# A change to a kernel

A Trainium2 kernel in Tile. Each change is traced through the code before it is run; then its result is given, and at the end why.

## The kernel

This version passes the check below. Parts that the changes do not touch are left out, as marked.

~~~python
from contextlib import ExitStack
import concourse.bass as bass
import concourse.tile as tile
from concourse import mybir
from concourse._compat import with_exitstack
from concourse.masks import make_identity
F32 = mybir.dt.float32
I32 = mybir.dt.int32
AF = mybir.ActivationFunctionType
ALU = mybir.AluOpType
AX = mybir.AxisListType
PSUM = bass.MemoryType.PSUM
DRAM = bass.MemoryType.DRAM
P = 128
SUB = 4
# ... lines 16 to 22 left out
EARLY = 4
# ... lines 24 to 49 left out
):
    nc = tc.nc
    N, D = x.shape
    NET = src.shape[1]
    KB = D // P
    NP = router_t.shape[1]
    NE = b2.shape[0]
    HID = w1.shape[1]
    F = HID // NE
    NF = -(-HID // P)
    fsz = [min(P, HID - f * P) for f in range(NF)]
    NBASE = -(-((NE - 2) * F) // P)
    chunks = []
    base = 0
# ... lines 64 to 68 left out
    NCH = len(chunks)
    def tokens(t, c):
        b, r = chunks[c]
        return t[b : b + r * SUB, :].rearrange("(p s) d -> p s d", s=SUB)
    const = ctx.enter_context(tc.tile_pool(name="const", bufs=1))
    small = ctx.enter_context(tc.tile_pool(name="small", bufs=4))
    dram = ctx.enter_context(tc.tile_pool(name="dram", bufs=1, space=DRAM))
# ... lines 76 to 79 left out
    ones = const.tile([P, 1], F32, name="ones")
# ... lines 81 to 84 left out
    nc.gpsimd.iota(iota_w, pattern=[[1, WIN - 1]], base=0, channel_multiplier=0,
                   allow_small_or_imprecise_dtypes=True)
    until = const.tile([P, P], F32, name="until")
    nc.gpsimd.memset(until, 1.0)
    nc.gpsimd.affine_select(until, until, pattern=[[1, P]], compare_op=ALU.is_ge, fill=0.0,
                            base=0, channel_multiplier=-1)
    from_last = const.tile([P, P], F32, name="from_last")
    nc.gpsimd.memset(from_last, 1.0)
    nc.gpsimd.affine_select(from_last, from_last, pattern=[[0, P]], compare_op=ALU.is_ge, fill=0.0,
                            base=1 - P, channel_multiplier=1)
    node = const.tile([P, NCH, SUB], F32, name="node")
    nc.gpsimd.iota(node, pattern=[[P * SUB, NCH], [1, SUB]], base=0, channel_multiplier=SUB,
                   allow_small_or_imprecise_dtypes=True)
    earlier = const.tile([P, P], F32, name="earlier")
    nc.gpsimd.memset(earlier, 1.0)
    nc.gpsimd.affine_select(earlier, earlier, pattern=[[-1, P]], compare_op=ALU.is_gt,
                            fill=0.0, base=0, channel_multiplier=1)
    spare = const.tile([P, 1], F32, name="spare")
    nc.gpsimd.iota(spare, pattern=[[0, 1]], base=N, channel_multiplier=1,
                   allow_small_or_imprecise_dtypes=True)
# ... lines 105 to 109 left out
    stats2 = const.tile([P, NCH, SUB, 2], F32, name="stats2")
# ... lines 111 to 113 left out
    z_d = [dram.tile([r, SUB, D], F32, name=f"z_d{c}") for c, (_, r) in enumerate(chunks)]
    x1_d = [dram.tile([r, SUB, D], F32, name=f"x1_d{c}") for c, (_, r) in enumerate(chunks)]
# ... lines 116 to 131 left out
    def normalize(o, t, r, mv, pool=0):
        for s in range(SUB):
            (nc.vector if s < SUB - pool else nc.gpsimd).tensor_scalar(
                o[:r, s, :], t[:r, s, :], mv[:r, s, 0:1], mv[:r, s, 1:2],
                op0=ALU.subtract, op1=ALU.mult)
    def transposed(o, t, r, psum, tag):
        for kb in range(KB):
            pt = psum.tile([P, SUB * P], F32, name="pt", tag=tag)
            for s in range(SUB):
                nc.tensor.transpose(pt[:, s * r : (s + 1) * r], t[:r, s, kb * P : (kb + 1) * P],
                                    ident[:r, :r])
            (nc.scalar.copy if kb % 2 else nc.vector.tensor_copy)(
                o[:, kb, : SUB * r], pt[:, : SUB * r])
    def times(po, t, s, r, w):
        for kb in range(KB):
            nc.tensor.matmul(po[:r, :], t[:, kb, s * r : (s + 1) * r], w[:, kb, :],
                             start=kb == 0, stop=kb == KB - 1)
    with ExitStack() as ph:
        ep = ph.enter_context(tc.tile_pool(name="edge", bufs=1))
        ew = ph.enter_context(tc.tile_pool(name="edge_w", bufs=3))
        wp = ph.enter_context(tc.tile_pool(name="b_w", bufs=1))
# ... lines 153 to 155 left out
        xp = keys_ctx.enter_context(tc.tile_pool(name="b_xn", bufs=EARLY, side="right"))
        b_io = keys_ctx.enter_context(tc.tile_pool(name="b_io", bufs=2, side="right"))
        psum_e = ph.enter_context(tc.tile_pool(name="edge_ps", bufs=2, space=PSUM))
        psum = ph.enter_context(tc.tile_pool(name="b_ps", bufs=6, space=PSUM))
        norm_ctx = ph.enter_context(ExitStack())
        tmp = norm_ctx.enter_context(tc.tile_pool(name="edge_t", bufs=1))
        a_io = norm_ctx.enter_context(tc.tile_pool(name="a_io", bufs=4))
        normal = []
        def normal_rows(n):
            for c in range(len(normal), min(len(normal) + n, NCH)):
                r = chunks[c][1]
                xt = (xp if c < EARLY else a_io).tile([P, SUB, D], F32, name="xn")
                nc.sync.dma_start(xt[:r], tokens(x, c))
                mv = small.tile([P, SUB, 2], F32, name="mv")
                row_stats(xt, r, mv)
                normalize(xt, xt, r, mv, 2)
                nc.scalar.dma_start(tokens(xn_d, c), xt[:r])
                normal.append(xt)
# ... lines 174 to 178 left out
        wq = wp.tile([P, KB, D], F32, name="wq")
        G = wp.tile([P, KB, D], F32, name="G")
# ... lines 181 to 188 left out
        def place_edges():
            nc.sync.dma_start(src_sb, src)
            nc.sync.dma_start(w_sb, edge_w)
            dst_sb = tmp.tile([P, NET], I32, name="dst_sb", tag="whole")
            nc.sync.dma_start(dst_sb, dst)
            row_sb = tmp.tile([P, NW * BATCH], I32, name="row_sb")
            nc.sync.dma_start(row_sb[:, :NET], dst[0:1, :].to_broadcast([P, NET]))
# ... lines 196 to 199 left out
            nc.vector.tensor_tensor(gap, bases[:, 1:], bases[:, :NW], ALU.subtract)
            nc.vector.tensor_copy(place, dst_sb)
            def by_window_of(t, per_window, o, op):
                full = NET // BATCH
                nc.vector.tensor_tensor(
                    o[:, : full * BATCH].rearrange("p (w j) -> p w j", j=BATCH),
                    t[:, : full * BATCH].rearrange("p (w j) -> p w j", j=BATCH),
                    per_window[:, :full, None].to_broadcast([P, full, BATCH]), op)
                if full < NW:
                    nc.vector.tensor_tensor(
                        o[:, full * BATCH :], t[:, full * BATCH :],
                        per_window[:, full : full + 1].to_broadcast([P, NET - full * BATCH]), op)
            by_window_of(place, bases, place, ALU.subtract)
            by_window_of(place, gap, on_w, ALU.is_equal)
            nc.vector.tensor_tensor(on_w, on_w, w_sb, ALU.mult)
            nc.vector.memset(jump[:, 0:1], 1.0)
            nc.vector.tensor_scalar(jump[:, 1:], gap[:, : NW - 1], -1.0, float(WIN), op0=ALU.mult, op1=ALU.add)
            good = tmp.tile([P, NET], F32, name="good", tag="whole")
            by_window_of(place, gap, good, ALU.is_le)
            nc.vector.scalar_tensor_tensor(good, place, 0.0, good, op0=ALU.is_ge, op1=ALU.mult)
            nc.vector.scalar_tensor_tensor(good, place, float(WIN - 1), good, op0=ALU.is_lt, op1=ALU.mult,
                                           accum_out=count[:, 0:1])
            nc.vector.tensor_scalar(good[:, :NW], gap, 0.0, None, op0=ALU.is_ge)
            nc.vector.scalar_tensor_tensor(good[:, : NW - 1], gap[:, : NW - 1], float(WIN), good[:, : NW - 1],
                                           op0=ALU.is_lt, op1=ALU.mult, accum_out=count[:, 1:2])
        ALL_GOOD = P * (NET + NW - 1)
        def find_rows(c):
            at = ew.tile([P, SUB], F32, name="at")
            for s in range(SUB):
                past = ew.tile([P, NW], F32, name="past", bufs=1)
                nc.vector.scalar_tensor_tensor(past, bases[:, :NW], node[:, c, s : s + 1], jump,
                                               op0=ALU.is_le, op1=ALU.mult, accum_out=at[:, s : s + 1])
            nc.vector.tensor_tensor(at, at, node[:, c], ALU.add)
            nc.vector.tensor_scalar(row_of[:, c], at, float(ZERO_ROW), None, op0=ALU.min)
        pools = {}
        def edges(i):
# ... lines 236 to 238 left out
            for j in range(BATCH):
                for h in range(GROUP):
                    k = h * BATCH + j
                    if k < n:
                        m[k] = pools["m"].tile([P, D], F32, name="msg")
                        nc.gpsimd.indirect_dma_start(
                            out=m[k], out_offset=None, in_=xn_d,
                            in_offset=bass.IndirectOffsetOnAxis(ap=src_sb[:, t0 + k : t0 + k + 1], axis=0))
# ... lines 247 to 249 left out
            nc.vector.tensor_tensor(
                sel[:, :n, 1:], iota_w[:, None, :].to_broadcast([P, n, WIN - 1]),
                place[:, t0 : t0 + n, None].to_broadcast([P, n, WIN - 1]), ALU.is_equal)
            nc.vector.tensor_tensor(
                sel[:, :n, 1:], sel[:, :n, 1:],
                w_sb[:, t0 : t0 + n, None].to_broadcast([P, n, WIN - 1]), ALU.mult)
            nc.vector.tensor_copy(sel[:, :n, 0:1], on_w[:, t0 : t0 + n, None])
            pm = psum_e.tile([P, D], F32, name="pm")
            for j in range(BATCH):
                for h in range(GROUP):
                    k = h * BATCH + j
                    if k < n or j == 0:
                        nc.tensor.matmul(pm[h * WIN : (h + 1) * WIN, :], sel[:, k, :], m[k] if k < n else m[0],
                                         start=j == 0, stop=j == BATCH - 1 or k >= n - 1, skip_group_check=True)
            part = ew.tile([P, D], F32, name="part")
            nc.scalar.copy(part, pm)
# ... lines 266 to 269 left out
        def next_nodes():
            pn = psum.tile([P, NJ], F32, name="pnext", tag="ps")
# ... lines 272 to 277 left out
        def carry_loads(b):
            r = min(P, NW - b * P)
            on = ew.tile([P, D], F32, name="on", bufs=1)
            nc.scalar.dma_start(on[:r], by_window[b * P : b * P + r, 0, :])
            own = ew.tile([P, D], F32, name="own", bufs=1)
            nc.scalar.dma_start(own[:r], by_window[b * P + 1 : b * P + 1 + r, 1, :])
            held["loads"] = on, own
        def carry(b):
            r = min(P, NW - b * P)
            on, own = held.pop("loads")
            to = bases[:, b * P + 1 : b * P + 1 + r]
            same = ew.tile([P, P], F32, name="same", bufs=1)
            nc.vector.scalar_tensor_tensor(same[:r, :r], to[:r], nexts[:r, b : b + 1], until[:r, :r],
                                           op0=ALU.is_equal, op1=ALU.mult)
            if b:
                same0 = ew.tile([P, P], F32, name="same0", bufs=1)
                nc.vector.scalar_tensor_tensor(same0[:, :r], to, bases[:, b * P : b * P + 1], from_last[:, :r],
                                               op0=ALU.is_equal, op1=ALU.mult)
            pt = psum.tile([P, D], F32, name="pcarry", tag="ps")
            nc.tensor.matmul(pt[:r], same[:r, :r], on[:r], start=True, stop=not b)
            if b:
                nc.tensor.matmul(pt[:r], same0[:, :r], held["total"], start=False, stop=True)
            if b < NJ - 1:
                held["total"] = ew.tile([P, D], F32, name="total", bufs=2)
                nc.scalar.copy(held["total"], pt)
            nc.vector.tensor_tensor(own[:r], own[:r], pt[:r], ALU.add)
# ... lines 304 to 306 left out
        TOTAL = PRODUCT * KB * ((NCH - EARLY) * 2 * KB + (NCH - LAST) * 2 * SUB)
# ... lines 308 to 317 left out
        def work(us):
            done[1] += us
            if not pools:
                normal_rows(int(done[1] / EARLY_TOTAL * (NCH + 1)) + 2 - len(normal))
                return
            edges_to(min(NQ, int(NQ * done[1] / TOTAL)))
        in_order = ph.enter_context(ExitStack())
        in_order.enter_context(tc.manual_schedule(engines={mybir.EngineType.PE}))
# ... lines 326 to 328 left out
        def context():
            ready = to_sum[:1]
            if to_turn:
                xn, r, cb, kt, fade = to_turn.pop()
                pt = psum.tile([P, SUB, P], F32, name="pkt", tag="ps")
                for s in range(SUB):
                    nc.tensor.transpose(pt[:r, s, :], kt[:, s * r : (s + 1) * r], ident)
                ktok = b_io.tile([P, SUB, P], F32, name="ktok")
                (nc.vector.tensor_copy if cb % 2 else nc.scalar.copy)(ktok[:r], pt[:r])
                to_sum.append((xn, r, cb, ktok, fade))
            for xn, r, cb, ktok, fade in ready:
                to_sum.pop(0)
                pc = psum.tile([P, D], F32, name="pc", tag="ps")
                for s in range(SUB):
                    nc.tensor.matmul(pc, ktok[:r, s, :], xn[:r, s, :],
# ... lines 344 to 346 left out
                else:
                    nc.vector.scalar_tensor_tensor(G[:, cb, :], G[:, cb, :], fade, pc,
                                                   op0=ALU.mult, op1=ALU.add)
                work(SUB * PRODUCT)
        for c, (_, r) in enumerate(chunks):
            n = SUB * r
            if c == EARLY:
                normal_rows(NCH)
                place_edges()
                next_nodes()
                norm_ctx.close()
                done[1] = 0.0
                pools["m"] = ph.enter_context(tc.tile_pool(name="edge_m", bufs=4 * GROUP * BATCH,
                                                           reuse_waits="tile"))
# ... lines 361 to 363 left out
            if c < EARLY:
                xn = normal[c]
            else:
                xn = xp.tile([P, SUB, D], F32, name="xn")
                nc.sync.dma_start(xn[:r], tokens(xn_d, c))
            xnT = b_io.tile([P, KB, SUB * P], F32, name="xnT")
            transposed(xnT, xn, r, psum, "ps")
            nc.scalar.dma_start(xnT_d[c], xnT[:, :, :n])
            context()
            last, neg_max = neg_max, small.tile([P, KB], F32, name="neg_max")
            for cb in range(KB):
                pk = psum.tile([P, SUB * P], F32, name="pk", tag="ps")
                for kb in range(KB):
                    nc.tensor.matmul(pk[:, :n], wk[:, kb, cb * P : (cb + 1) * P], xnT[:, kb, :n],
                                     start=kb == 0, stop=kb == KB - 1)
                nm = neg_max[:, cb : cb + 1]
                nc.vector.tensor_reduce(nm, pk[:, :n], axis=AX.X, op=ALU.max, negate=True)
                if last is not None:
                    nc.vector.tensor_tensor(nm, nm, last[:, cb : cb + 1], ALU.min)
                kt = b_io.tile([P, SUB * P], F32, name="kt")
                rs = small.tile([P, 1], F32, name="rs")
                nc.scalar.activation(kt[:, :n], pk[:, :n], AF.Exp, bias=nm, accum_out=rs)
                fade = None
                if last is None:
                    nc.vector.tensor_copy(ksum[:, cb : cb + 1], rs)
                else:
                    fade = small.tile([P, 1], F32, name="fade", bufs=6)
                    nc.scalar.activation(fade, last[:, cb : cb + 1], AF.Exp, bias=nm, scale=-1.0)
                    nc.vector.scalar_tensor_tensor(ksum[:, cb : cb + 1], ksum[:, cb : cb + 1], fade,
                                                   rs, op0=ALU.mult, op1=ALU.add)
                work(KB * PRODUCT)
                context()
                to_turn.append((xn, r, cb, kt, fade))
# ... lines 397 to 402 left out
        keys_ctx.close()
        with ExitStack() as pb:
            tmp = pb.enter_context(tc.tile_pool(name="c_tmp", bufs=1, side="right", reuse_waits="tile"))
            rk = small.tile([P, KB], F32, name="rk")
            nc.vector.reciprocal(rk, ksum)
            GT = tmp.tile([P, KB, D], F32, name="GT")
            transposed(GT, G, P, psum, "ps")
# ... lines 410 to 412 left out
            for cb in range(KB):
                pc = psum.tile([P, P], F32, name="pctx", tag="ps")
                for kb in range(KB):
                    nc.tensor.matmul(pc, GT[:, kb, cb * P : (cb + 1) * P],
                                     wv[:, kb, cb * P : (cb + 1) * P],
                                     start=kb == 0, stop=kb == KB - 1)
                for b in (0, HEAD):
                    blk = slice(b, b + HEAD)
                    nc.vector.tensor_scalar(heads[blk, cb, blk], pc[blk, blk],
                                            rk[blk, cb : cb + 1], QSCALE, op0=ALU.mult, op1=ALU.mult)
                edges_to(done[0] + 1)
                pt = psum.tile([P, P], F32, name="pht", tag="ps")
                nc.tensor.transpose(pt, heads[:, cb, :], ident)
                headsT = small.tile([P, P], F32, name="headsT", bufs=2)
                nc.vector.tensor_copy(headsT, pt)
                pm = psum.tile([P, D], F32, name="pmix", tag="ps")
                nc.tensor.matmul(pm, headsT, wo[:, cb, :], start=True, stop=True)
                nc.scalar.copy(mix[:, cb, :], pm)
        kv_ctx.close()
        with ExitStack() as pb:
            io = pb.enter_context(tc.tile_pool(name="c_io", bufs=2, side="right", reuse_waits="tile"))
            def queries(c, r, before_last):
                n = SUB * r
                xnT = io.tile([P, KB, SUB * P], F32, name="xnT")
                nc.sync.dma_start(xnT[:, :, :n], xnT_d[c])
                qt = io.tile([P, SUB, D], F32, name="qt")
                for s in range(SUB):
                    if s == SUB - 1:
                        before_last()
                    pq = psum.tile([P, D], F32, name="pq", tag="ps")
                    times(pq, xnT, s, r, wq)
# ... lines 444 to 446 left out
                    nc.vector.tensor_reduce(nm[:r], pq[:r, :].rearrange("p (h e) -> p h e", e=HEAD),
                                            axis=AX.X, op=ALU.max, negate=True)
                    nc.vector.tensor_tensor(q3, pq[:r, :].rearrange("p (h e) -> p h e", e=HEAD),
                                            nm[:r, :, None].to_broadcast([r, D // HEAD, HEAD]), ALU.add)
                    nc.scalar.activation(qt[:r, s, :], qt[:r, s, :], AF.Exp)
                    qs = small.tile([P, D // HEAD], F32, name="qs")
                    nc.vector.tensor_reduce(qs[:r], q3, axis=AX.X, op=ALU.add)
                    nc.vector.reciprocal(qs[:r], qs[:r])
                    nc.vector.tensor_tensor(q3, q3, qs[:r, :, None].to_broadcast([r, D // HEAD, HEAD]),
                                            ALU.mult)
                return qt
            def turned(c, r, qt):
                xt = io.tile([P, SUB, D], F32, name="xt")
                nc.sync.dma_start(xt[:r], tokens(x, c))
                qT = io.tile([P, KB, SUB * P], F32, name="qT", bufs=1)
                transposed(qT, qt, r, psum, "ps")
                return c, r, qT, xt
            def mixed(c, r, qT, xt):
                ot = io.tile([P, SUB, D], F32, name="ot")
                for s in range(SUB):
                    po = psum.tile([P, D], F32, name="po", tag="ps")
                    times(po, qT, s, r, mix)
                    work(KB * PRODUCT)
                    nc.scalar.copy(ot[:r, s, :], po[:r, :])
                mv = small.tile([P, SUB, 2], F32, name="mv")
                row_stats(ot, r, mv)
                for s in range(SUB):
                    nc.vector.scalar_tensor_tensor(ot[:r, s, :], ot[:r, s, :], mv[:r, s, 0:1],
                                                   gamma_b[:r], op0=ALU.subtract, op1=ALU.mult)
                    nc.vector.scalar_tensor_tensor(ot[:r, s, :], ot[:r, s, :], mv[:r, s, 1:2],
                                                   xt[:r, s, :], op0=ALU.mult, op1=ALU.add)
                nc.sync.dma_start(y_d[c], ot[:r])
            late = []
            for c, (_, r) in enumerate(chunks):
                qt = queries(c, r, lambda: late.append(turned(*late.pop())) if late else None)
                if late:
                    mixed(*late.pop())
                late.append((c, r, qt))
            mixed(*turned(*late.pop()))
            edges_to(NQ)
            carry_loads(NJ - 1)
            carry(NJ - 1)
        in_order.close()
        with ExitStack() as pb:
            fp = pb.enter_context(tc.tile_pool(name="far", bufs=1))
            n_good = fp.tile([P, 1], F32, name="n_good")
            nc.vector.tensor_reduce(n_good, count, axis=AX.X, op=ALU.add)
            pn = psum.tile([1, 1], F32, name="pn", tag="ps")
            nc.tensor.matmul(pn, n_good, ones, start=True, stop=True)
            n_far = fp.tile([1, 1], I32, name="n_far")
            nc.vector.tensor_scalar(n_far, pn, -1.0, float(ALL_GOOD), op0=ALU.mult, op1=ALU.add)
            any_far = nc.values_load(n_far[0:1, 0:1], min_val=0, max_val=ALL_GOOD)
            with tc.If(any_far > 0):
                view = part_d[:far_rows, :].rearrange("(b p) d -> p b d", p=P)
                for b in range(0, far_rows // P, 8):
                    nc.sync.dma_start(view[:, b : b + 8, :], zero[:, None, :].to_broadcast([P, 8, D]))
                nc.vector.tensor_copy(row_of, node)
                dst_sb = fp.tile([P, NET], I32, name="dst_far")
                nc.sync.dma_start(dst_sb, dst)
                with tc.For_i(0, NET) as t:
                    cs = fp.tile([P, 1], I32, name="cs")
                    nc.vector.tensor_copy(cs, src_sb[:, bass.ds(t, 1)])
                    cd = fp.tile([P, 1], F32, name="cd")
                    nc.vector.tensor_copy(cd, dst_sb[:, bass.ds(t, 1)])
                    cw = fp.tile([P, 1], F32, name="cw")
                    nc.vector.tensor_copy(cw, w_sb[:, bass.ds(t, 1)])
                    m = fp.tile([P, D], F32, name="m_far")
                    nc.gpsimd.indirect_dma_start(
                        out=m, out_offset=None, in_=xn_d,
                        in_offset=bass.IndirectOffsetOnAxis(ap=cs, axis=0))
                    pd = psum.tile([P, P], F32, name="pd", tag="ps")
                    nc.tensor.transpose(pd, cd.to_broadcast([P, P]), ident)
                    sel = fp.tile([P, P], F32, name="sel_far")
                    nc.vector.tensor_scalar(sel, pd, cd, cw, op0=ALU.is_equal, op1=ALU.mult)
                    before = fp.tile([P, P], F32, name="before")
                    seen = fp.tile([P, 1], F32, name="seen")
                    nc.vector.scalar_tensor_tensor(before, pd, cd, earlier, op0=ALU.is_equal,
                                                   op1=ALU.mult, accum_out=seen)
                    off = fp.tile([P, 1], F32, name="off")
                    nc.vector.tensor_scalar(off, cd, spare, None, op0=ALU.subtract)
                    nc.vector.scalar_tensor_tensor(off, seen, 0.0, off, op0=ALU.is_equal, op1=ALU.mult)
                    to_far = fp.tile([P, 1], I32, name="to_far")
                    nc.vector.tensor_scalar(to_far, off, spare, None, op0=ALU.add)
                    pm = psum.tile([P, D], F32, name="pm_far", tag="ps")
                    nc.tensor.matmul(pm, sel, m, start=True, stop=True)
                    part = fp.tile([P, D], F32, name="part_far")
                    nc.vector.tensor_copy(part, pm)
# ... lines 534 to 557 stand in the diff
                nc.gpsimd.indirect_dma_start(
                    out=at[:r, s, :], out_offset=None, in_=part_d,
                    in_offset=bass.IndirectOffsetOnAxis(ap=row_of[:r, c, s : s + 1], axis=0))
            yt = io.tile([P, SUB, D], F32, name="yt")
            nc.sync.dma_start(yt[:r], y_d[c])
            aT = io.tile([P, KB, SUB * P], F32, name="aT")
            transposed(aT, at, r, psum, "pt")
            gt = io.tile([P, SUB, D], F32, name="gt")
            for s in range(SUB):
# ... lines 567 to 588 stand in the diff
        for j, part in enumerate(parts):
            nc.gpsimd.memset(pw[:, j, i : i + 1], part / 6)
# ... lines 591 to 707 stand in the diff
    import concourse.bacc as bacc
    from concourse.bass_utils import run_bass_kernel_spmd
    def by_tile(a):
        return a.reshape(-1, P).T
    hidden = L0_ffn_b1.size
    whole = hidden // P * P
    b1 = L0_ffn_b1.reshape(-1)
    given = {
        "x": x,
        "src": by_tile(src),
        "dst": by_tile(dst),
        "edge_w": by_tile(edge_weight),
        "gnn_w": L0_gnn_W,
        "gnn_bias": L0_gnn_bias.reshape(1, -1),
        "w_qkv_t": L0_mix_w_qkv.T,
        "w_out_t": L0_mix_w_out.T,
        "gamma": L0_mix_gamma.reshape(1, -1),
        "router_t": L0_ffn_router_w.T,
        "w1": L0_ffn_W1.transpose(1, 0, 2).reshape(-1, hidden),
        "b1_a": by_tile(b1[:whole]),
        "b1_b": b1[whole:].reshape(-1, 1),
        "w2": L0_ffn_W2.reshape(hidden, -1),
        "b2": L0_ffn_b2,
    }
    nc = bacc.Bacc("TRN2", target_bir_lowering=False, num_devices=1)
    arrays, args = {}, []
    for name, a in given.items():
        a = np.ascontiguousarray(a)
        arrays[f"in_{name}"] = a
        args.append(nc.dram_tensor(f"in_{name}", a.shape, mybir.dt.from_np(a.dtype), kind="ExternalInput").ap())
    args.append(nc.dram_tensor("out_x", x.shape, F32, kind="ExternalOutput").ap())
    with tile.TileContext(nc) as tc:
        gps_layer_kernel(tc, *args)
    r = run_bass_kernel_spmd(nc, [arrays], core_ids=[0])
    return r.results[0]["out_x"]
~~~

## The check

Each version is built for the chip and then run in the instruction-level simulator with its race detector on. The run must end, and the outputs must be finite and agree with the reference within bounds. A version can fail by a data race, a semaphore race, a deadlock, NaN or inf, wrong values, a read of memory that it has not written, or a refusal by the build. The simulator fills memory that was never written with NaN and refuses most reads of bytes that still belong to an earlier tile. Tile gives a tile its slot at its first write; tiles of one tag take their slots in the order in which the code first writes them, while other ready work may be reordered; a deadlock over slots is found when the kernel is built. The race detector takes semaphore waits and drains, with what follows from them, as order. Queue order serves between TensorE's matmuls and transposes, except in the row-tile case below; on another engine it does not order a compute instruction's write after an earlier compute instruction's read, whatever the distance. It also counts as data races, when nothing orders them, two engines on one PSUM bank and 32-partition quadrant, reads included; two matmuls from different row tiles of one tiling mode into one bank and quadrant; and two Pool instructions in which different Q7 cores both read or both write the same 16 partitions, the cores being counted from each operand's start partition. A wait on an engine's compute instruction covers its earlier compute instructions. Most reads of SBUF or PSUM bytes last written under another tensor's name are refused, padding included.

## Change 1, to the kernel above

~~~diff
--- before.py
+++ after.py
@@ -534,24 +534,44 @@
                     nc.gpsimd.indirect_dma_start(
                         out=part_d, out_offset=bass.IndirectOffsetOnAxis(ap=to_far, axis=0),
                         in_=part, in_offset=None, compute_op=ALU.add)
+    PAIRS = NBASE // 2
+    PLAIN = range(2 * PAIRS, NBASE)
+    HALF = 2 * P
+    KH, DH = KB // 2, D // 2
+    assert KB % 2 == 0 and NF - NBASE <= PAIRS and all(fsz[f] == P for f in range(NBASE))
     wp = ctx.enter_context(tc.tile_pool(name="f_w", bufs=1))
-    w1_sb = wp.tile([P, KB, HID], F32, name="w1_sb")
-    w2_sb = wp.tile([P, NF, D], F32, name="w2_sb")
+    w1_sb = wp.tile([P, KB, NBASE * P], F32, name="w1_sb")
+    w2_sb = wp.tile([P, NBASE, D], F32, name="w2_sb")
+    w1_sum = wp.tile([P, 4, KH, PAIRS * P], F32, name="w1_sum")
+    w2_sum = wp.tile([P, 4, PAIRS, DH], F32, name="w2_sum")
     b1_sb = wp.tile([P, NF], F32, name="b1_sb")
     b2_sb = wp.tile([NE, D], F32, name="b2_sb")
+    b2_b = wp.tile([P, D], F32, name="b2_b")
     rw_sb = wp.tile([P, KB, NP], F32, name="rw_sb")
-    wg = wp.tile([P, KB, D], F32, name="wg")
-    nc.sync.dma_start(wg, gnn_w.rearrange("(k p) d -> p k d", p=P))
     nc.scalar.dma_start(rw_sb, router_t.rearrange("(k p) d -> p k d", p=P))
     nc.scalar.dma_start(b1_sb[:, : NF - 1], b1_a)
     nc.scalar.dma_start(b1_sb[: fsz[-1], NF - 1 :], b1_b)
     nc.scalar.dma_start(b2_sb, b2)
-    psum_m = ctx.enter_context(tc.tile_pool(name="m_ps", bufs=1, space=PSUM))
-    xsum = wp.tile([P, SUB, D], F32, name="xsum")
-    nc.gpsimd.memset(xsum, 0.0)
+    def sums_of(o, a11, a12, a21, a22):
+        nc.vector.tensor_tensor(o[0], a21, a22, ALU.add)
+        nc.vector.tensor_tensor(o[2], a11, a21, ALU.subtract)
+        nc.vector.tensor_tensor(o[1], o[0], a11, ALU.subtract)
+        nc.vector.tensor_tensor(o[3], a12, o[1], ALU.subtract)
+    def sums_for(o, b11, b12, b21, b22):
+        nc.vector.tensor_tensor(o[0], b12, b11, ALU.subtract)
+        nc.vector.tensor_tensor(o[2], b22, b12, ALU.subtract)
+        nc.vector.tensor_tensor(o[1], b22, o[0], ALU.subtract)
+        nc.vector.tensor_tensor(o[3], b21, o[1], ALU.subtract)
+    psum_r = ctx.enter_context(tc.tile_pool(name="r_ps", bufs=1, space=PSUM))
+    pmean = psum_r.tile([1, D], F32, name="pmean")
     with ExitStack() as ph:
-        io = ph.enter_context(tc.tile_pool(name="d_io", bufs=2))
-        psum = ph.enter_context(tc.tile_pool(name="d_ps", bufs=3, space=PSUM))
+        dp = ph.enter_context(tc.tile_pool(name="d_w", bufs=1, side="right", reuse_waits="tile"))
+        wg = dp.tile([P, KB, D], F32, name="wg")
+        nc.sync.dma_start(wg, gnn_w.rearrange("(k p) d -> p k d", p=P))
+        xsum = dp.tile([P, SUB, D], F32, name="xsum")
+        nc.gpsimd.memset(xsum, 0.0)
+        io = ph.enter_context(tc.tile_pool(name="d_io", bufs=2, side="right", reuse_waits="tile"))
+        psum = ph.enter_context(tc.tile_pool(name="d_ps", bufs=3, space=PSUM, reuse_waits="tile"))
         for c, (_, r) in enumerate(chunks):
             at = io.tile([P, SUB, D], F32, name="at")
             for s in range(SUB):
@@ -567,22 +587,26 @@
                 po = psum.tile([P, D], F32, name="po")
                 times(po, aT, s, r, wg)
                 nc.vector.tensor_tensor(gt[:r, s, :], po[:r, :], bias_b[:r], ALU.add)
-            nc.vector.scalar_tensor_tensor(yt[:r], gt[:r], 0.0, yt[:r], op0=ALU.max, op1=ALU.add)
+                if c == NCH - 1:
+                    nc.vector.scalar_tensor_tensor(yt[:r, s, :], gt[:r, s, :], 0.0, yt[:r, s, :],
+                                                   op0=ALU.max, op1=ALU.add)
+            if c < NCH - 1:
+                nc.vector.scalar_tensor_tensor(yt[:r], gt[:r], 0.0, yt[:r], op0=ALU.max, op1=ALU.add)
             nc.scalar.dma_start(x1_d[c], yt[:r])
             mv = stats2[:, c]
             row_stats(yt, r, mv)
-            xn = io.tile([P, SUB, D], F32, name="xn")
-            normalize(xn, yt, r, mv)
-            nc.gpsimd.tensor_tensor(xsum[:r], xsum[:r], xn[:r], ALU.add)
-        for kb in range(KB):
-            nc.scalar.dma_start(w1_sb[:, kb, :], w1[kb * P : (kb + 1) * P, :])
-        whole = (NF - 1) * P
-        nc.scalar.dma_start(w2_sb[:, : NF - 1, :], w2[:whole, :].rearrange("(f p) d -> p f d", p=P))
-        nc.scalar.dma_start(w2_sb[: fsz[-1], NF - 1, :], w2[whole:, :])
-    pmean = psum_m.tile([1, D], F32, name="pmean")
-    for s in range(SUB):
-        nc.tensor.matmul(pmean, ones, xsum[:, s, :], start=s == 0, stop=s == SUB - 1)
-    psum_r = ctx.enter_context(tc.tile_pool(name="r_ps", bufs=1, space=PSUM))
+            normalize(gt, yt, r, mv)
+            if c < NCH - 1:
+                nc.gpsimd.tensor_tensor(xsum[:r], xsum[:r], gt[:r], ALU.add)
+            if c == NCH // 2:
+                for kb in range(KB):
+                    nc.sync.dma_start(w1_sb[:, kb, :], w1[kb * P : (kb + 1) * P, : NBASE * P])
+                nc.sync.dma_start(w2_sb, w2[: NBASE * P, :].rearrange("(f p) d -> p f d", p=P))
+            if c == NCH - 4:
+                p_half, q_half = slice(0, PAIRS * P), slice(PAIRS * P, 2 * PAIRS * P)
+                sums_of([w1_sum[:, i] for i in range(4)], w1_sb[:, :KH, p_half], w1_sb[:, KH:, p_half],
+                        w1_sb[:, :KH, q_half], w1_sb[:, KH:, q_half])
+    last = gt
     pw = wp.tile([1, NE, NP], F32, name="pw")
     nc.gpsimd.memset(pw, 0.0)
     for i, parts in enumerate(PARTITIONS_OF_6):
@@ -591,117 +615,251 @@
     iota = wp.tile([1, NP], F32, name="iota")
     nc.gpsimd.iota(iota, pattern=[[1, NP]], base=0, channel_multiplier=0,
                    allow_small_or_imprecise_dtypes=True)
-    owner = wp.tile([NE, HID], F32, name="owner")
+    ones_row = wp.tile([1, P], F32, name="ones_row")
+    nc.gpsimd.memset(ones_row, 1.0)
+    owner = wp.tile([P, NF, NE], F32, name="owner")
     nc.gpsimd.memset(owner, 1.0)
-    nc.gpsimd.affine_select(owner, owner, pattern=[[1, HID]], compare_op=ALU.is_ge, fill=0.0,
-                            base=0, channel_multiplier=-F)
-    nc.gpsimd.affine_select(owner, owner, pattern=[[-1, HID]], compare_op=ALU.is_ge, fill=0.0,
-                            base=F - 1, channel_multiplier=F)
+    nc.gpsimd.affine_select(owner, owner, pattern=[[P, NF], [-F, NE]], compare_op=ALU.is_ge, fill=0.0,
+                            base=0, channel_multiplier=1)
+    nc.gpsimd.affine_select(owner, owner, pattern=[[-P, NF], [F, NE]], compare_op=ALU.is_ge, fill=0.0,
+                            base=F - 1, channel_multiplier=-1)
     mean = wp.tile([1, D], F32, name="mean")
-    nc.vector.tensor_scalar(mean, pmean, 1.0 / N, None, op0=ALU.mult)
-    pr = psum_r.tile([P, D], F32, name="pr")
-    for kb in range(KB):
-        nc.tensor.matmul(pr[:, kb : kb + 1], mean[:, kb * P : (kb + 1) * P], ones[0:1], start=True, stop=True)
     meanT = wp.tile([P, KB], F32, name="meanT")
-    nc.vector.tensor_copy(meanT, pr[:, :KB])
-    pl = psum_r.tile([P, D], F32, name="pl", tag="pr")
-    for kb in range(KB):
-        nc.tensor.matmul(pl[0:1, :NP], meanT[:, kb : kb + 1], rw_sb[:, kb, :],
-                         start=kb == 0, stop=kb == KB - 1)
     lm = wp.tile([1, 8], F32, name="lm")
-    nc.vector.tensor_reduce(lm[:, 0:1], pl[0:1, :NP], axis=AX.X, op=ALU.max, negate=True)
     probs = wp.tile([1, NP], F32, name="probs")
-    nc.scalar.activation(probs, pl[0:1, :NP], AF.Exp, bias=lm[:, 0:1], accum_out=lm[:, 1:2])
-    nc.vector.reciprocal(lm[:, 2:3], lm[:, 1:2])
-    nc.vector.tensor_scalar(probs, probs, lm[:, 2:3], None, op0=ALU.mult)
     top = wp.tile([1, 2], F32, name="top")
-    hot = []
-    rest = probs
-    for k in range(2):
-        nc.vector.tensor_reduce(top[:, k : k + 1], rest, axis=AX.X, op=ALU.max)
-        at = wp.tile([1, NP], F32, name=f"top_at{k}")
-        nc.vector.tensor_scalar(at, rest, top[:, k : k + 1], -100.0, op0=ALU.is_equal, op1=ALU.mult)
-        nc.vector.tensor_tensor(at, at, iota, ALU.add)
-        first = wp.tile([1, 1], F32, name=f"first{k}")
-        nc.vector.tensor_reduce(first, at, axis=AX.X, op=ALU.min)
-        hk = wp.tile([1, NP], F32, name=f"hot{k}")
-        nc.vector.tensor_scalar(hk, at, first, None, op0=ALU.is_equal)
-        hot.append(hk)
-        if k == 0:
-            rest = wp.tile([1, NP], F32, name="rest")
-            nc.vector.scalar_tensor_tensor(rest, hk, -2.0, probs, op0=ALU.mult, op1=ALU.add)
-    nc.vector.tensor_tensor(lm[:, 3:4], top[:, 0:1], top[:, 1:2], ALU.add)
-    nc.vector.reciprocal(lm[:, 4:5], lm[:, 3:4])
-    nc.vector.tensor_scalar(top, top, lm[:, 4:5], None, op0=ALU.mult)
     comb = wp.tile([1, NP], F32, name="comb")
-    nc.vector.tensor_scalar(comb, hot[0], top[:, 0:1], None, op0=ALU.mult)
-    nc.vector.scalar_tensor_tensor(comb, hot[1], top[:, 1:2], comb, op0=ALU.mult, op1=ALU.add)
-    nc.vector.tensor_tensor(pw, pw, comb[:, None, :].to_broadcast([1, NE, NP]), ALU.mult)
     e_row = wp.tile([1, NE], F32, name="e_row")
-    nc.vector.tensor_reduce(e_row, pw, axis=AX.X, op=ALU.add)
-    nc.vector.scalar_tensor_tensor(e_row, e_row, 1e-6, e_row, op0=ALU.is_gt, op1=ALU.mult)
     more = wp.tile([1, 1], F32, name="more")
-    nc.vector.tensor_reduce(more, e_row[:, NE - 2 :], axis=AX.X, op=ALU.max)
     n_more = wp.tile([1, 1], I32, name="n_more")
-    nc.vector.tensor_scalar(n_more, more, 0.0, None, op0=ALU.is_gt)
-    pe = psum_r.tile([P, D], F32, name="pe", tag="pr")
-    nc.tensor.matmul(pe[:NE, 0:1], e_row, ones[0:1], start=True, stop=True)
     e_col = wp.tile([NE, P], F32, name="e_col")
-    nc.vector.tensor_copy(e_col, pe[:NE, 0:1].to_broadcast([NE, P]))
-    ps = psum_r.tile([P, D], F32, name="ps", tag="pr")
-    for f in range(NF):
-        nc.tensor.matmul(ps[: fsz[f], f : f + 1], owner[:, f * P : f * P + fsz[f]], e_col[:, 0:1],
-                         start=True, stop=True)
     scale = wp.tile([P, NF], F32, name="scale")
-    nc.vector.tensor_copy(scale[:, : NF - 1], ps[:, : NF - 1])
-    nc.vector.tensor_copy(scale[: fsz[-1], NF - 1 :], ps[: fsz[-1], NF - 1 : NF])
-    for f in range(NF):
-        nc.vector.tensor_scalar(w2_sb[: fsz[f], f, :], w2_sb[: fsz[f], f, :],
-                                scale[: fsz[f], f : f + 1], None, op0=ALU.mult)
-    pb2 = psum_r.tile([P, D], F32, name="pb2", tag="pr")
-    nc.tensor.matmul(pb2, e_col, b2_sb, start=True, stop=True)
-    b2_b = wp.tile([P, D], F32, name="b2_b")
-    nc.vector.tensor_copy(b2_b, pb2)
-    io = ctx.enter_context(tc.tile_pool(name="f_io", bufs=2))
-    hp = ctx.enter_context(tc.tile_pool(name="f_h", bufs=NBASE + 6))
-    psum = ctx.enter_context(tc.tile_pool(name="f_ps", bufs=2, space=PSUM))
-    def experts(blocks, more):
+    def mean_row():
+        r = chunks[-1][1]
+        for s in range(SUB):
+            nc.tensor.matmul(pmean, ones, xsum[:, s, :], start=s == 0, stop=False)
+        for s in range(SUB):
+            nc.tensor.matmul(pmean, ones[:r], last[:r, s, :], start=False, stop=s == SUB - 1)
+        nc.vector.tensor_scalar(mean, pmean, 1.0 / N, None, op0=ALU.mult)
+    def mean_column():
+        pr = psum_r.tile([P, D], F32, name="pr")
+        for kb in range(KB):
+            nc.tensor.matmul(pr[:, kb : kb + 1], mean[:, kb * P : (kb + 1) * P], ones[0:1], start=True, stop=True)
+        nc.vector.tensor_copy(meanT, pr[:, :KB])
+    def weights_of_experts():
+        pl = psum_r.tile([P, D], F32, name="pl", tag="pr")
+        for kb in range(KB):
+            nc.tensor.matmul(pl[0:1, :NP], meanT[:, kb : kb + 1], rw_sb[:, kb, :],
+                             start=kb == 0, stop=kb == KB - 1)
+        nc.vector.tensor_reduce(lm[:, 0:1], pl[0:1, :NP], axis=AX.X, op=ALU.max, negate=True)
+        nc.scalar.activation(probs, pl[0:1, :NP], AF.Exp, bias=lm[:, 0:1], accum_out=lm[:, 1:2])
+        nc.vector.reciprocal(lm[:, 2:3], lm[:, 1:2])
+        nc.vector.tensor_scalar(probs, probs, lm[:, 2:3], None, op0=ALU.mult)
+        hot = []
+        rest = probs
+        for k in range(2):
+            nc.vector.tensor_reduce(top[:, k : k + 1], rest, axis=AX.X, op=ALU.max)
+            at = wp.tile([1, NP], F32, name=f"top_at{k}")
+            nc.vector.tensor_scalar(at, rest, top[:, k : k + 1], -100.0, op0=ALU.is_equal, op1=ALU.mult)
+            nc.vector.tensor_tensor(at, at, iota, ALU.add)
+            first = wp.tile([1, 1], F32, name=f"first{k}")
+            nc.vector.tensor_reduce(first, at, axis=AX.X, op=ALU.min)
+            hk = wp.tile([1, NP], F32, name=f"hot{k}")
+            nc.vector.tensor_scalar(hk, at, first, None, op0=ALU.is_equal)
+            hot.append(hk)
+            if k == 0:
+                rest = wp.tile([1, NP], F32, name="rest")
+                nc.vector.scalar_tensor_tensor(rest, hk, -2.0, probs, op0=ALU.mult, op1=ALU.add)
+        nc.vector.tensor_tensor(lm[:, 3:4], top[:, 0:1], top[:, 1:2], ALU.add)
+        nc.vector.reciprocal(lm[:, 4:5], lm[:, 3:4])
+        nc.vector.tensor_scalar(top, top, lm[:, 4:5], None, op0=ALU.mult)
+        nc.vector.tensor_scalar(comb, hot[0], top[:, 0:1], None, op0=ALU.mult)
+        nc.vector.scalar_tensor_tensor(comb, hot[1], top[:, 1:2], comb, op0=ALU.mult, op1=ALU.add)
+        nc.vector.tensor_tensor(pw, pw, comb[:, None, :].to_broadcast([1, NE, NP]), ALU.mult)
+        nc.vector.tensor_reduce(e_row, pw, axis=AX.X, op=ALU.add)
+        nc.vector.scalar_tensor_tensor(e_row, e_row, 1e-6, e_row, op0=ALU.is_gt, op1=ALU.mult)
+        nc.vector.tensor_reduce(more, e_row[:, NE - 2 :], axis=AX.X, op=ALU.max)
+        nc.vector.tensor_scalar(n_more, more, 0.0, None, op0=ALU.is_gt)
+    def weigh(f, at):
+        m = fsz[f]
+        if at % 2:
+            nc.scalar.activation(w2_sb[:m, at, :], w2_sb[:m, at, :], AF.Copy, scale=scale[:m, f : f + 1])
+        else:
+            nc.vector.tensor_scalar(w2_sb[:m, at, :], w2_sb[:m, at, :], scale[:m, f : f + 1], None, op0=ALU.mult)
+    def weighed():
+        pe = psum_r.tile([P, D], F32, name="pe", tag="pr")
+        nc.tensor.matmul(pe[:, :NE], ones_row, e_row, start=True, stop=True)
+        nc.tensor.matmul(pe[:NE, NE : NE + 1], e_row, ones[0:1], start=True, stop=True)
+        nc.vector.tensor_tensor(owner, owner, pe[:, None, :NE].to_broadcast([P, NF, NE]), ALU.mult)
+        nc.vector.tensor_reduce(scale, owner, axis=AX.X, op=ALU.add)
+        nc.vector.tensor_copy(e_col, pe[:NE, NE : NE + 1].to_broadcast([NE, P]))
+        for f in range(NBASE):
+            weigh(f, f)
+        p_half, q_half = slice(0, PAIRS), slice(PAIRS, 2 * PAIRS)
+        sums_for([w2_sum[:, i] for i in range(4)], w2_sb[:, p_half, :DH], w2_sb[:, p_half, DH:],
+                 w2_sb[:, q_half, :DH], w2_sb[:, q_half, DH:])
+    def bias_rows():
+        pb2 = psum_r.tile([P, D], F32, name="pb2", tag="pr")
+        nc.tensor.matmul(pb2, e_col, b2_sb, start=True, stop=True)
+        nc.vector.tensor_copy(b2_b, pb2)
+    io = ctx.enter_context(tc.tile_pool(name="f_io", bufs=1, reuse_waits="tile"))
+    hp = ctx.enter_context(tc.tile_pool(name="f_h", bufs=1, reuse_waits="tile"))
+    sp = ctx.enter_context(tc.tile_pool(name="f_s", bufs=2, reuse_waits="tile"))
+    psum = ctx.enter_context(tc.tile_pool(name="f_ps", bufs=6, space=PSUM, reuse_waits="tile"))
+    def product(o, lhs, rhs, start=True, stop=True):
+        n = len(lhs)
+        for j in range(n):
+            nc.tensor.matmul(o, lhs[j], rhs[j], start=start and j == 0, stop=stop and j == n - 1,
+                             skip_group_check=True)
+    def rows_in(c):
+        r = chunks[c][1]
+        xt = io.tile([P, SUB, D], F32, name="xt", bufs=2)
+        nc.sync.dma_start(xt[:r], x1_d[c])
+        xn = io.tile([P, SUB, D], F32, name="xn")
+        normalize(xn, xt, r, stats2[:, c])
+        return xt, xn
+    def turned_in(c, xn):
+        r = chunks[c][1]
+        h = 2 * r
+        xnT = io.tile([P, KB, SUB * P], F32, name="xnT")
+        transposed(xnT, xn, r, psum, "ps")
+        xs = io.tile([P, 4, KH, HALF], F32, name="xs")
+        sums_for([xs[:, i, :, :h] for i in range(4)], xnT[:, :KH, :h], xnT[:, :KH, h : 2 * h],
+                 xnT[:, KH:, :h], xnT[:, KH:, h : 2 * h])
+        return xnT, xs
+    def hidden(c, xnT, xs, between):
+        r = chunks[c][1]
+        h = 2 * r
+        pairs, plain = [], []
+        def w(half, f):
+            return [w1_sb[:, half * KH + j, f * P : (f + 1) * P] for j in range(KH)]
+        def ws(i, p):
+            return [w1_sum[:, i, j, p * P : (p + 1) * P] for j in range(KH)]
+        def t(half, side):
+            return [xnT[:, half * KH + j, side * h : (side + 1) * h] for j in range(KH)]
+        def ts(i):
+            return [xs[:, i, j, :h] for j in range(KH)]
+        def gelu(o, x, f):
+            nc.scalar.activation(o, x, AF.Gelu, bias=b1_sb[:, f : f + 1])
+        for p in range(PAIRS):
+            q = p + PAIRS
+            px, py, pz = (psum.tile([P, 2, HALF], F32, name=name, tag="ps") for name in ("px", "py", "pz"))
+            px, py, pz = px[:, :, :h], py[:, :, :h], pz[:, :, :h]
+            product(px[:, 0], w(0, p), t(0, 0))
+            product(px[:, 1], ws(1, p), ts(1))
+            product(py[:, 0], ws(0, p), ts(0))
+            product(py[:, 1], ws(2, p), ts(2))
+            product(pz[:, 0], ws(3, p), t(1, 1))
+            product(pz[:, 1], w(1, q), ts(3))
+            u = sp.tile([P, HALF], F32, name="u")[:, :h]
+            nc.vector.tensor_tensor(u, px[:, 0], px[:, 1], ALU.add)
+            product(px[:, 0], w(1, p), t(1, 0), start=False)
+            v = sp.tile([P, 2, HALF], F32, name="v")[:, :, :h]
+            nc.vector.tensor_tensor(v, py, u[:, None, :].to_broadcast([P, 2, h]), ALU.add)
+            both = sp.tile([P, HALF], F32, name="both")[:, :h]
+            nc.vector.tensor_tensor(both, v[:, 1], py[:, 0], ALU.add)
+            nc.vector.tensor_tensor(v, v, pz, ALU.add)
+            hh = hp.tile([P, 7, HALF], F32, name=f"hh{p}")
+            h21 = sp.tile([P, HALF], F32, name="h21")[:, :h]
+            gelu(h21, v[:, 0], p)
+            gelu(hh[:, 2, :h], both, q)
+            gelu(hh[:, 0, :h], px[:, 0], p)
+            gelu(hh[:, 1, :h], v[:, 1], q)
+            sums_of([hh[:, 3 + i, :h] for i in range(4)], hh[:, 0, :h], hh[:, 1, :h], h21, hh[:, 2, :h])
+            pairs.append(hh)
+            if between:
+                between.pop(0)()
+        for f in PLAIN:
+            ph1 = psum.tile([P, SUB * P], F32, name="ph1", tag="ps")
+            product(ph1[:, : 2 * h], w(0, f) + w(1, f), [xnT[:, kb, : 2 * h] for kb in range(KB)])
+            hf = hp.tile([P, SUB * P], F32, name=f"hf{f}")
+            gelu(hf[:, : 2 * h], ph1[:, : 2 * h], f)
+            plain.append(hf)
+        for step in between:
+            step()
+        return pairs, plain
+    def rows_out(c, xt, pairs, plain):
+        r = chunks[c][1]
+        nc.gpsimd.tensor_tensor(xt[:r], xt[:r], b2_b[:r, None, :].to_broadcast([r, SUB, D]), ALU.add)
+        def w(f_half, d_half):
+            return [w2_sb[:, f_half * PAIRS + p, d_half * DH : (d_half + 1) * DH] for p in range(PAIRS)]
+        def ws(i):
+            return [w2_sum[:, i, p, :] for p in range(PAIRS)]
+        def w_plain(d_half):
+            return [w2_sb[:, f, d_half * DH : (d_half + 1) * DH] for f in PLAIN]
+        for s in range(SUB // 2):
+            s2 = s + SUB // 2
+            def a(i):
+                return [hh[:, i, s * r : (s + 1) * r] for hh in pairs]
+            def a_plain(s):
+                return [hf[:, s * r : (s + 1) * r] for hf in plain]
+            px, py, pz = (psum.tile([P, 2, DH], F32, name=name, tag="ps") for name in ("px", "py", "pz"))
+            px, py, pz = px[:r], py[:r], pz[:r]
+            product(px[:, 0], a(0), w(0, 0))
+            product(px[:, 1], a(4), ws(1))
+            product(py[:, 0], a(3), ws(0))
+            product(py[:, 1], a(5), ws(2))
+            product(pz[:, 0], a(6) + a_plain(s), w(1, 1) + w_plain(1))
+            product(pz[:, 1], a(2) + a_plain(s2), ws(3) + w_plain(0))
+            u = sp.tile([P, DH], F32, name="u")[:r]
+            nc.vector.tensor_tensor(u, px[:, 0], px[:, 1], ALU.add)
+            product(px[:, 0], a(1) + a_plain(s), w(1, 0) + w_plain(0), start=False)
+            v = sp.tile([P, 2, DH], F32, name="v")[:r]
+            nc.vector.tensor_tensor(v, py, u[:, None, :].to_broadcast([r, 2, DH]), ALU.add)
+            product(py[:, 0], a_plain(s2), w_plain(1), start=False)
+            nc.vector.tensor_tensor(xt[:r, s2, DH:], xt[:r, s2, DH:], v[:, 1], ALU.add)
+            nc.vector.tensor_tensor(v, v, pz, ALU.add)
+            nc.vector.tensor_tensor(xt[:r, s, :DH], xt[:r, s, :DH], px[:, 0], ALU.add)
+            nc.vector.tensor_tensor(xt[:r, s2, DH:], xt[:r, s2, DH:], py[:, 0], ALU.add)
+            nc.vector.tensor_tensor(xt[:r, s, DH:], xt[:r, s, DH:], v[:, 0], ALU.add)
+            nc.vector.tensor_tensor(xt[:r, s2, :DH], xt[:r, s2, :DH], v[:, 1], ALU.add)
+        nc.sync.dma_start(tokens(out, c), xt[:r])
+        nc.scalar.dma_start(z_d[c], xt[:r])
+    with tc.manual_schedule(engines={mybir.EngineType.PE}):
+        xt, xn = rows_in(0)
+        turn = turned_in(0, xn)
+        router = [mean_row, mean_column, weights_of_experts, weighed, bias_rows]
+        for c in range(NCH):
+            if c + 1 < NCH:
+                nxt = rows_in(c + 1)
+            units = hidden(c, *turn, router if c == 0 else [])
+            if c + 1 < NCH:
+                turn = turned_in(c + 1, nxt[1])
+            rows_out(c, xt, *units)
+            if c + 1 < NCH:
+                xt, xn = nxt
+    any_more = nc.values_load(n_more[0:1, 0:1], min_val=0, max_val=1)
+    with tc.If(any_more > 0):
+        blocks = range(NBASE, NF)
+        units = HID - NBASE * P
+        for kb in range(KB):
+            nc.sync.dma_start(w1_sb[:, kb, :units], w1[kb * P : (kb + 1) * P, NBASE * P :])
+        for f in blocks:
+            m = fsz[f]
+            nc.sync.dma_start(w2_sb[:m, f - NBASE, :], w2[f * P : f * P + m, :])
+            weigh(f, f - NBASE)
         for c, (_, r) in enumerate(chunks):
             n = SUB * r
-            xt = io.tile([P, SUB, D], F32, name="xt", bufs=3)
-            nc.sync.dma_start(xt[:r], x1_d[c])
-            xn = io.tile([P, SUB, D], F32, name="xn")
-            normalize(xn, xt, r, stats2[:, c])
+            xt, xn = rows_in(c)
             xnT = io.tile([P, KB, SUB * P], F32, name="xnT")
-            transposed(xnT, xn, r, psum, "pt")
-            if more:
-                nc.sync.dma_start(xt[:r], z_d[c])
-            else:
-                nc.gpsimd.tensor_tensor(xt[:r], xt[:r], b2_b[:r, None, :].to_broadcast([r, SUB, D]), ALU.add)
-            hT = {}
+            transposed(xnT, xn, r, psum, "ps")
+            nc.sync.dma_start(xt[:r], z_d[c])
+            hT = []
             for f in blocks:
-                m = fsz[f]
-                ph1 = psum.tile([P, SUB * P], F32, name="ph1")
-                for kb in range(KB):
-                    nc.tensor.matmul(ph1[:m, :n], w1_sb[:, kb, f * P : f * P + m], xnT[:, kb, :n],
-                                     start=kb == 0, stop=kb == KB - 1)
-                hf = hp.tile([P, SUB * P], F32, name="hf")
-                nc.scalar.activation(hf[:m, :n], ph1[:m, :n], AF.Gelu, bias=b1_sb[:m, f : f + 1])
-                hT[f] = hf
+                m, at = fsz[f], (f - NBASE) * P
+                ph1 = psum.tile([P, SUB * P], F32, name="ph1", tag="ps")
+                product(ph1[:m, :n], [w1_sb[:, kb, at : at + m] for kb in range(KB)],
+                        [xnT[:, kb, :n] for kb in range(KB)])
+                hh = hp.tile([P, 7, HALF], F32, name=f"hh{f - NBASE}")
+                hf = hh[:m, 0:2, :].rearrange("p a b -> p (a b)")
+                nc.scalar.activation(hf[:, :n], ph1[:m, :n], AF.Gelu, bias=b1_sb[:m, f : f + 1])
+                hT.append(hf)
             for s in range(SUB):
-                po = psum.tile([P, D], F32, name="po")
-                for f in blocks:
-                    m = fsz[f]
-                    nc.tensor.matmul(po[:r, :], hT[f][:m, s * r : (s + 1) * r], w2_sb[:m, f, :],
-                                     start=f == blocks[0], stop=f == blocks[-1])
+                po = psum.tile([P, D], F32, name="po", tag="ps")
+                product(po[:r, :], [hf[:, s * r : (s + 1) * r] for hf in hT],
+                        [w2_sb[: fsz[f], f - NBASE, :] for f in blocks])
                 nc.vector.tensor_tensor(xt[:r, s, :], xt[:r, s, :], po[:r, :], ALU.add)
             nc.sync.dma_start(tokens(out, c), xt[:r])
-            if not more:
-                nc.scalar.dma_start(z_d[c], xt[:r])
-    experts(range(NBASE), False)
-    any_more = nc.values_load(n_more[0:1, 0:1], min_val=0, max_val=1)
-    with tc.If(any_more > 0):
-        experts(range(NBASE, NF), True)
 def kernel(x, src, dst, edge_weight, L0_gnn_W, L0_gnn_bias, L0_mix_w_qkv, L0_mix_w_out, L0_mix_gamma,
            L0_ffn_router_w, L0_ffn_W1, L0_ffn_b1, L0_ffn_W2, L0_ffn_b2):
     import numpy as np
~~~

### Trace

1. The diff in order.
 - Far tail and weights: adds PAIRS, PLAIN, HALF=256, KH, DH. `w1_sb` and `w2_sb` shrink to NBASE blocks; `w1_sum` and `w2_sum` are added in `f_w`, and `b2_b` moves up.
 - `sums_of` and `sums_for` are added (VectorE). `psum_r` opens early with `pmean`.
 - Phase d: `wg` and `xsum` go to the right-side pool `d_w`; `d_io` goes right. `xn` becomes `gt`. Weight loads move to c == NCH//2 and `w1_sum` to c == NCH-4. The last chunk's `gt` is kept as `last`.
 - Router: split into five steps run inside `hidden` of chunk 0; `owner` changes to [P, NF, NE].
 - Experts: `f_io`, `f_h`, `f_s`, six PSUM buffers under tag "ps", Winograd's seven products in `hidden` and `rows_out`, and PE under manual order.
 - Rare `tc.If` branch: reloads `w1_sb` and `w2_sb`, reuses `hh` tiles.

2. PSUM space. `r_ps` holds `pmean` and `pr`, two banks. Phase d adds 3 x `pt` and 3 x `po`, which makes 8. After it closes, `f_ps` has 6 buffers of one tag, 6 + 2 = 8. This fits if the earlier pools are closed, and the `ph` stack that held them has ended.

3. Algebra of `sums_of`: o0 = a21+a22, o2 = a11-a21, o1 = o0-a11, o3 = a12-o1. `sums_for`: o0 = b12-b11, o2 = b22-b12, o1 = b22-o0, o3 = b21-o1. These are Winograd's S and T with the signs usual for T4 reversed. The product U = A11B11 + S2T2, then U + S3T3 + S1T1 gives C22, U + S3T3 + A22(T4) gives C21, U + S1T1 + S4B22 gives C12.

4. Do the blocks of `hidden` match? Here the stationary side is W1: w(0,p) is A11 transposed. `w1_sum` was made from (KH first, p), (KH second, p), (first, q), (second, q), hence a11, a12, a21, a22. `py[:, 0]` = S1T1, `py[:, 1]` = S3T3, `pz[:, 0]` = S4B22, `pz[:, 1]` = A22T4. v0 = U + S1T1, plus pz0, is C12 (p, second tokens). v1 = U + S3T3, plus pz1, is C21 (q, first tokens); `both` = C22. C12 goes to `h21` with bias p, C21 to `hh[:, 1]` with bias q. In `sums_of` for the second layer, tokens are the rows: a11 = hh0, a12 = hh1, a21 = h21, a22 = hh2. That agrees.

5. The top-left block is C11 = A11B11 + A12B21. It is built in `px[:, 0]` by two separated products. How large is `px`? [P, 2, 256] fp32 is 2 x 1024 = 2048 B, exactly one bank; both halves share bank and quadrants. Full chunk: r=128, h=256. Pair p=0 runs on PE, with KH matmuls per product:
 - `product(px[:, 0], w(0, p), t(0, 0))`: the first matmul has start=True, clears the bank's bits, writes columns 0..255 and sets their bits.
 - `product(px[:, 1], ws(1, p), ts(1))`: its first matmul also has start=True. The Trainium skill's PSUM page states that the clear covers the whole 2 KiB bank on the written quadrants, data untouched. The bits of columns 0..255 are now 0; those of 256..511 are set.
 - VectorE reads both halves for `u`; the data of both is intact, so `u` is right.
 - `product(px[:, 0], w(1, p), t(1, 0), start=False)`: the bits are clear, so its first matmul overwrites A11B11, and later ones add to that.
 The suspicion is whether anything sets the bits of columns 0..255 again between. The four intervening products go to `py` and `pz`, other banks. VectorE does not touch the bits. Nothing restores them, so `px[:, 0]` ends as A12B21 alone.

6. Who reads it? `gelu(hh[:, 0, :h], px[:, 0], p)` takes the hidden values of the first token half for every paired block, in every chunk. Last chunk: a smaller h moves the slices, yet `px[:, 1]` still begins at column 256 of the same bank. `skip_group_check=True` in `product` takes away a group check that might have objected. Finite values follow, since the operands are finite.

7. `rows_out` repeats this. [P, 2, DH] is one bank if D=512, and `px[:, 0]` then `px[:, 1]` are both started before `product(px[:, 0], a(1) + a_plain(s), ..., start=False)`. `product(py[:, 0], a_plain(s2), w_plain(1), start=False)` replaces S1T1 after `py[:, 1]` has cleared its bits, when PLAIN is not empty. The output loses more terms.

8. Router steps. `mean_row` starts `pmean` once and accumulates only in it, so no second start intervenes. `pr` and `pe` take single-column or separate complete matmuls, where cleared bits do no harm because data stays. `pe[:, :NE]` comes from `ones_row` with K=1, output [P, NE], legal.

9. `owner[p, f, e]`: P*f + p - F*e >= 0 and F-1 - P*f - p + F*e >= 0; it marks the expert of hidden unit P*f+p. `scale` sums over e. The rows past HID in the last block get 0 or no use. This holds.

10. `xsum` and `last` are read in `mean_row` after their pools have closed. Could new `f_io` or `f_s` tiles take those bytes? If `u` had to wait for the mean's matmuls, while PE's later product waits for `u`, PE would deadlock. Sizes and layout depend on left-out dimensions and const tiles, so this stays open.

11. Weight loads: `w1_sb` is read by `sums_of` at NCH-4, after the load at NCH//2 if NCH is 8 or more; NCH is not printed. The rows of `last[:r]` were written by `normalize(gt, ...)`. Chunk 0's `xnT` is written over :2h and its `xs` over :h before use.

12. In the rare branch `w1_sb` is overwritten after its readers, which Tile tracks; `hh[:m, 0:2, :]` merges adjacent dims, fine. The single-group products there accumulate correctly.

13. Weighing: the overwritten half-product is certain on every schedule, as PE keeps this order, and touches half the tokens of each chunk. The closed-pool reads are possible only. A build-time deadlock from step 10 would come earlier, but no printed line establishes it. The forecast is finite wrong outputs.

Verdict before the run: it gives wrong values (chance of passing: 19 in 100).

### Result

The version was refused by the build.

~~~text
AssertionError: tensor_tensor: in0 and in1 cannot both be in PSUM; an instruction reads at most one non-scalar input from PSUM (copy one to SBUF first)
  line 898, in kernel: gps_layer_kernel(tc, *args)
  line 825, in gps_layer_kernel: units = hidden(c, *turn, router if c == 0 else [])
  line 755, in hidden: nc.vector.tensor_tensor(u, px[:, 0], px[:, 1], ALU.add)
~~~

## Trying a fix

The message refuses a `tensor_tensor` whose in0 and in1 both lie in PSUM. At line 755, in `hidden`, `u` is the sum of `px[:, 0]` and `px[:, 1]`, two halves of one PSUM tile; 825 and 898 are only its callers. Change 1 added the line, and `rows_out` repeats it. The repair must bring one half to SBUF first: `u` itself can hold it, so no space is added. Steps 5 and 7 found a second fault in the same tiles: the start on half 1 clears the bits of half 0, which is added to later. Issuing half 1 first cures it for `px` in both functions and for `py` in `rows_out`, since half 1 is complete and never added to again. `pz` needs no change, as neither half is resumed.

~~~diff
--- before.py
+++ after.py
@@ -746,6 +746,6 @@
             px, py, pz = (psum.tile([P, 2, HALF], F32, name=name, tag="ps") for name in ("px", "py", "pz"))
             px, py, pz = px[:, :, :h], py[:, :, :h], pz[:, :, :h]
+            product(px[:, 1], ws(1, p), ts(1))
             product(px[:, 0], w(0, p), t(0, 0))
-            product(px[:, 1], ws(1, p), ts(1))
             product(py[:, 0], ws(0, p), ts(0))
             product(py[:, 1], ws(2, p), ts(2))
@@ -753,5 +753,6 @@
             product(pz[:, 1], w(1, q), ts(3))
             u = sp.tile([P, HALF], F32, name="u")[:, :h]
-            nc.vector.tensor_tensor(u, px[:, 0], px[:, 1], ALU.add)
+            nc.vector.tensor_copy(u, px[:, 1])
+            nc.vector.tensor_tensor(u, u, px[:, 0], ALU.add)
             product(px[:, 0], w(1, p), t(1, 0), start=False)
             v = sp.tile([P, 2, HALF], F32, name="v")[:, :, :h]
@@ -796,12 +797,13 @@
             px, py, pz = (psum.tile([P, 2, DH], F32, name=name, tag="ps") for name in ("px", "py", "pz"))
             px, py, pz = px[:r], py[:r], pz[:r]
+            product(px[:, 1], a(4), ws(1))
             product(px[:, 0], a(0), w(0, 0))
-            product(px[:, 1], a(4), ws(1))
+            product(py[:, 1], a(5), ws(2))
             product(py[:, 0], a(3), ws(0))
-            product(py[:, 1], a(5), ws(2))
             product(pz[:, 0], a(6) + a_plain(s), w(1, 1) + w_plain(1))
             product(pz[:, 1], a(2) + a_plain(s2), ws(3) + w_plain(0))
             u = sp.tile([P, DH], F32, name="u")[:r]
-            nc.vector.tensor_tensor(u, px[:, 0], px[:, 1], ALU.add)
+            nc.vector.tensor_copy(u, px[:, 1])
+            nc.vector.tensor_tensor(u, u, px[:, 0], ALU.add)
             product(px[:, 0], a(1) + a_plain(s), w(1, 0) + w_plain(0), start=False)
             v = sp.tile([P, 2, DH], F32, name="v")[:r]
~~~

Each `tensor_tensor` now reads at most one PSUM operand, and the half that is resumed is started last in its bank, so its bits stay set and the later products add. No tile, tag or byte is added. The risk is what the refusal hid: the router steps had not been built yet, and `mean_row` reads `xsum` and `last` after their pools closed, which may deadlock against PE's fixed order if the new tiles take those bytes. Chance of passing: 66 in 100.

The patched version deadlocked.

~~~text
DeadlockException: Deadlock detected!
  line 899, in kernel: with tile.TileContext(nc) as tc:
~~~

### A second try, on top of the first

The first fault is gone: the PSUM refusal no longer shows. The deadlock it hid is new; the message gives only line 899, the context's end, so the cycle is inferred. `xsum` and `last` lie in `d_w` and `d_io`, closed before `f_io`, `f_h` and `f_s` open, yet `mean_row` still reads them. A tile placed on their bytes must wait for those matmuls. PE's order is manual and puts them behind the transposes of chunk 0 and pair 0 of `hidden`. Those need `xn`, `xnT`, `xs` and `u`; likely, by left-out sizes, one of these lies on such bytes. Then each waits for the other, as step 10 suspected. PE has to meet the late readers before anything that needs a new tile. Keeping both pools open would also take away the cycle, but would hold their space, which may not be there.

~~~diff
--- before.py
+++ after.py
@@ -819,7 +819,8 @@
         nc.scalar.dma_start(z_d[c], xt[:r])
     with tc.manual_schedule(engines={mybir.EngineType.PE}):
+        mean_row()
         xt, xn = rows_in(0)
         turn = turned_in(0, xn)
-        router = [mean_row, mean_column, weights_of_experts, weighed, bias_rows]
+        router = [mean_column, weights_of_experts, weighed, bias_rows]
         for c in range(NCH):
             if c + 1 < NCH:
~~~

`mean_row` writes only `pmean` and `mean`, both in pools that stay open, and reads what phase d has finished, so it waits for no new tile. Any tile on the bytes of `xsum` or `last` then waits for matmuls already ahead in PE's order, and the cycle opens. The four other router steps stay between the pairs. The risk is another slot cycle, or a fault in parts not yet simulated, such as the rare branch. Chance of passing: 77 in 100.

The patched version passed the check.

The run confirms that the build now ends and the check passes; the patched version was not run on a chip. The patch cures the deadlock: `mean_row` no longer stands behind pair 0 of chunk 0, and each of the other four router steps moves up one place in the list that `hidden` takes them from. Which tile lay on the bytes of `xsum` or `last` remains a guess at left-out sizes. The reordered halves of `px` and `py` were never tested alone. The printed code shows no other place to mend.

## Why change 1 failed

The rule that decides the refusal is in the Trainium skill's PSUM page: a VectorE instruction may take at most one tensor input from PSUM. No size or order of matmuls matters. Before the change the experts' VectorE addition, that of `xt` and `po`, paired an SBUF tile with a PSUM tile. The copy into `u`, which comes from the SBUF pool `f_s`, restores this in both functions.

The refusal hid a deadlock. With `reuse_waits="tile"`, a tile of a later pool waits for the last use of the earlier tiles on its bytes, even where that use comes after their pool has closed. Where that last use is itself in PE's manual order, an instruction there that needs the later tile must therefore not stand before it. Before the change `xsum` lay in `f_w`, which stays open, and the matmuls into `pmean` stood before `f_io` and `f_h` were opened.

On a chip. The build refuses this version, so no program exists and nothing reaches a chip.

The trace in hindsight. Step 5 went wrong. It says "VectorE reads both halves for `u`; the data of both is intact, so `u` is right". It checked the bytes but not whether the instruction may read them. The tile call for `px` uses `psum`, opened with `space=PSUM`, and both operands of the add are named `px`; that was enough to see the refusal. Step 7 passed the same add in `rows_out` without comment. Step 6 says "for every paired block", but `px[:, 0]` feeds only block `p` of each pair; the first-half values of block `q` come from `v[:, 1]`. Step 13 then ranked wrong values first, although a build check comes before any value.

Step 10 described the form of the deadlock that the first try met, and rightly called it open.

The fault of the cleared bits follows from the PSUM page, but no run isolated it. The patched version does not have it: `product(px[:, 1], ws(1, p), ts(1))` comes first, and the start on `px[:, 0]` then clears only bits that no later matmul uses. The bits that it sets itself remain for the later product.

To carry over. When a change adds VectorE operations on matmul results, look up the memory space of both tensor inputs of each one: two views of one PSUM tile already break the limit of one PSUM tensor input. Do this before asking whether the values are right. Then, where an engine's order is manual, look for tiles read after their pool has closed, and either place that engine's late reads before any of its work that needs a tile which may take their bytes, or keep the pool open until they are done.
